# First version of a raw five-engine kernel: FP8 cross-product with gated residual, then a double-LayerNorm BitNet feed-forward block

A Trainium2 kernel in raw Bass, reviewed for correctness before it was run.

## The reference

~~~python
import numpy as np
import jax
import jax.numpy as jnp
def _softmax(x, axis=-1):
    return jax.nn.softmax(x, axis=axis)
def _gelu(x):
    return jax.nn.gelu(x, approximate=True)
def _silu(x):
    return jax.nn.silu(x)
def _sigmoid(x):
    return jax.nn.sigmoid(x)
def _layernorm(x, axis=-1, eps=1e-05):
    m = jnp.mean(x, axis=axis, keepdims=True)
    v = jnp.var(x, axis=axis, keepdims=True)
    return (x - m) / jnp.sqrt(v + eps)
def _scatter_add(tgt, idx, src, axis=0):
    return tgt.at[idx].add(src)
def _segment_sum(src, seg, n):
    return jax.ops.segment_sum(src, seg, n)
kernel_name = 'mk_flamingo_gated_d1_seqx_r8_c087d7'
def setup_inputs(seed: int=0):
    np.random.seed(seed)
    _w = jnp.asarray
    def _rec_inputs():
        import jax
        import jax.numpy as jnp
        _rk = jax.random.key(seed)
        x = -0.000125 + 0.9999 * jax.random.normal(jax.random.fold_in(_rk, 1), (4, 256, 256), jnp.float32)
        _lenS = 256 - jax.random.randint(jax.random.fold_in(_rk, 7), (4,), 0, max(1, 256 // 4) + 1, jnp.int32)
        _lenS2 = 256 - jax.random.randint(jax.random.fold_in(_rk, 8), (4,), 0, max(1, 256 // 4) + 1, jnp.int32)
        _ctx_2048P = jax.random.normal(jax.random.fold_in(_rk, 11), (4, 16, 256), jnp.float32)
        _ctx_2048c = jax.random.dirichlet(jax.random.fold_in(_rk, 511), 0.3 * jnp.ones((16,), jnp.float32), (4, 256))
        _ctx_2048t = jnp.einsum('bsk,bkd->bsd', _ctx_2048c, _ctx_2048P)
        _ctx_2048t = _ctx_2048t * jax.lax.rsqrt(jnp.mean(jnp.square(_ctx_2048t)) + 1e-12) * 0.953939
        ctx_2048 = -0.00010331 + 0.999899 * (_ctx_2048t + 0.3 * jax.random.normal(jax.random.fold_in(_rk, 611), (4, 256, 256), jnp.float32))
        _validS = jnp.arange(256)[None, :] < _lenS[:, None]
        _validS2 = jnp.arange(256)[None, :] < _lenS2[:, None]
        _causal = jnp.tril(jnp.ones((256, 256), dtype=bool))
        mask_Bx1xS2_ff0 = jnp.where(jnp.ones((4, 1, 256), dtype=bool), 0.0, -1000000000.0).astype(jnp.float32)
        _g = jax.random.normal(jax.random.fold_in(_rk, 9001), (2, 1), jnp.float32)
        _g = jnp.sign(_g) * jnp.maximum(jnp.abs(_g), 1.0) + (_g == 0) * 1.0
        g_xattn = _g[0]
        g_ffn = _g[1]
        return (x, ctx_2048, mask_Bx1xS2_ff0, g_xattn, g_ffn)
    x, ctx_2048, mask_Bx1xS2_ff0, g_xattn, g_ffn = _rec_inputs()
    def _L0_xattn_setup():
        import jax, jax.numpy as jnp
        import numpy as np
        FP8_E4M3_MAX = 448.0
        EPS = 1e-12
        def _fp8_quant_dequant(x):
            amax = jnp.max(jnp.abs(x))
            scale = FP8_E4M3_MAX / jnp.maximum(amax, EPS)
            q = jnp.clip(x * scale, -FP8_E4M3_MAX, FP8_E4M3_MAX).astype(jnp.float8_e4m3fn)
            return q.astype(jnp.float32) / scale
        key = jax.random.key(seed)
        k1, k2 = jax.random.split(key)
        B, M, K, N = (32, 64, 256, 256)
        inp = jax.random.normal(k1, (B, M, K), dtype=jnp.float32)
        weight = jax.random.normal(k2, (B, K, N), dtype=jnp.float32)
        bias = jnp.zeros((B, 1, N), dtype=jnp.float32)
        return {'input': inp, 'weight': weight, 'bias': bias}
    _L0_xattn_all = _L0_xattn_setup()
    _L0_xattn_in = {k: v for k, v in _L0_xattn_all.items() if k in ()}
    del _L0_xattn_all
    def _L0_ffn_setup():
        import jax, jax.numpy as jnp
        import numpy as np
        EPS_LN = 1e-05
        EPS_ACT = 1e-05
        EPS_W = 1e-08
        def _layer_norm(x):
            mu = jnp.mean(x, axis=-1, keepdims=True)
            xc = x - mu
            var = jnp.mean(xc * xc, axis=-1, keepdims=True)
            return xc * jax.lax.rsqrt(var + EPS_LN)
        def _activation_quant(x):
            scale = 127.0 / jnp.clip(jnp.max(jnp.abs(x), axis=-1, keepdims=True), EPS_ACT)
            return jnp.clip(jnp.round(x * scale), -128, 127) / scale
        def _weight_quant(w):
            scale = jnp.clip(jnp.mean(jnp.abs(w)), EPS_W)
            return jnp.clip(jnp.round(w / scale), -1, 1) * scale
        def _bitlinear(x, w, b):
            xn = _layer_norm(x)
            xq = _activation_quant(xn)
            wq = _weight_quant(w)
            return jnp.einsum('bsd,fd->bsf', xq, wq) + b
        key = jax.random.key(seed)
        k1, k2, k3, k4, k5 = jax.random.split(key, 5)
        d_model, d_ff = (256, 1024)
        B, S = (4, 256)
        x = jax.random.normal(k1, (B, S, d_model), dtype=jnp.float32)
        lim1 = 1.0 / np.sqrt(d_model)
        lim2 = 1.0 / np.sqrt(d_ff)
        w1 = jax.random.uniform(k2, (d_ff, d_model), jnp.float32, -lim1, lim1)
        b1 = jax.random.uniform(k3, (d_ff,), jnp.float32, -lim1, lim1)
        w2 = jax.random.uniform(k4, (d_model, d_ff), jnp.float32, -lim2, lim2)
        b2 = jax.random.uniform(k5, (d_model,), jnp.float32, -lim2, lim2)
        return {'x': x, 'w1': w1, 'b1': b1, 'w2': w2, 'b2': b2}
    _L0_ffn_all = _L0_ffn_setup()
    _L0_ffn_in = {k: v for k, v in _L0_ffn_all.items() if k in ('w1', 'b1', 'w2', 'b2')}
    del _L0_ffn_all
    return {'x': x, 'ctx_2048': ctx_2048, 'mask_Bx1xS2_ff0': mask_Bx1xS2_ff0, 'g_xattn': g_xattn, 'g_ffn': g_ffn, 'L0_ffn_w1': _L0_ffn_in['w1'], 'L0_ffn_b1': _L0_ffn_in['b1'], 'L0_ffn_w2': _L0_ffn_in['w2'], 'L0_ffn_b2': _L0_ffn_in['b2']}
def reference(x, ctx_2048, mask_Bx1xS2_ff0, g_xattn, g_ffn, L0_ffn_w1, L0_ffn_b1, L0_ffn_w2, L0_ffn_b2):
    import jax
    import jax.numpy as jnp
    def _L0_xattn_ref(input, weight, bias):
        import jax, jax.numpy as jnp
        import numpy as np
        FP8_E4M3_MAX = 448.0
        EPS = 1e-12
        def _fp8_quant_dequant(x):
            amax = jnp.max(jnp.abs(x))
            scale = FP8_E4M3_MAX / jnp.maximum(amax, EPS)
            q = jnp.clip(x * scale, -FP8_E4M3_MAX, FP8_E4M3_MAX).astype(jnp.float8_e4m3fn)
            return q.astype(jnp.float32) / scale
        x_dq = _fp8_quant_dequant(input)
        w_dq = _fp8_quant_dequant(weight)
        out = jnp.einsum('bmk,bkn->bmn', x_dq, w_dq)
        out = out + bias
        return out
    def _L0_ffn_ref(x, w1, b1, w2, b2):
        import jax, jax.numpy as jnp
        import numpy as np
        EPS_LN = 1e-05
        EPS_ACT = 1e-05
        EPS_W = 1e-08
        def _layer_norm(x):
            mu = jnp.mean(x, axis=-1, keepdims=True)
            xc = x - mu
            var = jnp.mean(xc * xc, axis=-1, keepdims=True)
            return xc * jax.lax.rsqrt(var + EPS_LN)
        def _activation_quant(x):
            scale = 127.0 / jnp.clip(jnp.max(jnp.abs(x), axis=-1, keepdims=True), EPS_ACT)
            return jnp.clip(jnp.round(x * scale), -128, 127) / scale
        def _weight_quant(w):
            scale = jnp.clip(jnp.mean(jnp.abs(w)), EPS_W)
            return jnp.clip(jnp.round(w / scale), -1, 1) * scale
        def _bitlinear(x, w, b):
            xn = _layer_norm(x)
            xq = _activation_quant(xn)
            wq = _weight_quant(w)
            return jnp.einsum('bsd,fd->bsf', xq, wq) + b
        h = _bitlinear(x, w1, b1)
        h = jax.nn.gelu(h, approximate=False)
        return _bitlinear(h, w2, b2)
    x = x + jnp.tanh(g_xattn[0]) * _L0_xattn_ref(_layernorm(x, axis=-1), ctx_2048, mask_Bx1xS2_ff0)
    x = x + jnp.tanh(g_ffn[0]) * _L0_ffn_ref(_layernorm(x, axis=-1), L0_ffn_w1, L0_ffn_b1, L0_ffn_w2, L0_ffn_b2)
    return x
_drawn_inputs = setup_inputs
def setup_inputs(seed=0):
    import zlib
    import numpy as np
    out = dict(_drawn_inputs(seed))
    spreads = {}
    factors = {'L0_ffn_b1': 8.0, 'L0_ffn_b2': 35.991}
    for name, (base, spread) in spreads.items():
        noise = np.random.default_rng([zlib.crc32(name.encode()), seed]).standard_normal(out[name].shape)
        drawn = base * np.exp(spread * noise) if base else spread * noise
        out[name] = jnp.asarray(drawn.astype(out[name].dtype))
    for name, factor in factors.items():
        out[name] = (out[name] * factor).astype(out[name].dtype)
    return out
~~~

## The kernel

A first version; none has passed the check yet.

The kernel computes both gated residual branches in one launch on five hand-synchronised engines. FP8 e4m3 rounding is emulated in fp32: a constant built from each value's exponent is added and then subtracted, and the negated quantised operands go to bf16 matmuls. The two consecutive LayerNorms collapse into one scale, int8 rounding leaves an fp16 number in the low half of an fp32 word, and ternary weights are transposed as positive minus negative parts. Batches are pipelined so that the first product of one batch overlaps the feed-forward of the batch before it.

~~~python
from contextlib import ExitStack
import concourse.bass as bass
from concourse import mybir
ALU = mybir.AluOpType
ACT = mybir.ActivationFunctionType
AX = mybir.AxisListType
F32 = mybir.dt.float32
BF16 = mybir.dt.bfloat16
F16 = mybir.dt.float16
I32 = mybir.dt.int32
P = 128
FP8_MAX = 448.0
FP8_EPS = 1e-12
EPS = 1e-5
EPS_ACT = 1e-5
EPS_W = 1e-8
Q_MAX = 127.0
ROUND = float(2**23 + 0x6600)
HALF_OFF = 1536.0
EXP_BITS = 0x7F800000
MANT_HALF = 0x00400000
UP = float(2**20)
LEAST = 1.5 * 2.0**14
def gated_fp8_bitnet(nc, x, ctx, mask, g_x, g_f, w1, b1, w2, b2, out):
    B, S, D = x.shape
    F = w1.shape[0]
    J = S // P
    KD = D // P
    KF = F // P
    T = B * J
    NB = 512
    NH = F // NB
    W_BLOCKS = NB // P
    W_TURNS = KF * KD // W_BLOCKS
    x_rows = x.rearrange("b (p j) d -> b p j d", j=J)
    out_rows = out.rearrange("b (p j) d -> b p j d", j=J)
    ctx_rows = ctx.rearrange("b (k p) n -> b p k n", p=P)
    w1_rows = w1.rearrange("(c p) d -> p c d", p=P)
    w2_rows = w2.rearrange("(c p) f -> p c f", p=P)
    with ExitStack() as es:
        def sb(name, shape, dt=F32):
            return es.enter_context(nc.sbuf_tensor(name, shape, dt))
        def pb(name, shape, dt=F32):
            return es.enter_context(nc.psum_tensor(name, shape, dt))
        def sem(name):
            return es.enter_context(nc.semaphore(name))
        x_sb = sb("x_sb", [P, B, J, D])
        ctx_sb = sb("ctx_sb", [P, B, KD, D])
        w1_sb = sb("w1_sb", [P, KF, D])
        w2_sb = sb("w2_sb", [P, KD, F])
        mask_sb = sb("mask_sb", [P, B, D])
        gates = sb("gates", [P, 2])
        b1_row = sb("b1_row", [1, F])
        b2_sb = sb("b2_sb", [P, D])
        ident_f = sb("ident_f", [P, P])
        ident_b = sb("ident_b", [P, P], BF16)
        nident_b = sb("nident_b", [P, P], BF16)
        ident_h = sb("ident_h", [P, P], F16)
        ones_f = sb("ones_f", [P, P])
        minus_half = sb("minus_half", [P, J])
        off_col = sb("off_col", [P, 1])
        x_stats = sb("x_stats", [P, B, J, 6])
        x_mv = sb("x_mv", [P, B, J, 2])
        x_rstd = sb("x_rstd", [P, B, J])
        x_ve = sb("x_ve", [P, B, J])
        x_nm = sb("x_nm", [P, B, J])
        x_nb = sb("x_nb", [P, B, J])
        xn = sb("xn", [P, B, J, D])
        part_max = sb("part_max", [P, 2, B])
        part_max2 = sb("part_max2", [P, 2])
        amax2 = sb("amax2", [2, 1])
        amax_diag = sb("amax_diag", [2, 2])
        amax = sb("amax", [P, 2])
        amax_inv = sb("amax_inv", [P, 2])
        fscale = sb("fscale", [P, 2])
        fscale_up = sb("fscale_up", [P, 2])
        tanh_g = sb("tanh_g", [P, 2])
        amax_prod = sb("amax_prod", [P, 1])
        coef = sb("coef", [P, 1])
        w_abs = sb("w_abs", [P, 2, 2])
        w_scale = sb("w_scale", [P, 2])
        w_sum = sb("w_sum", [P, 2])
        w_thr = sb("w_thr", [P, 2])
        w_nthr = sb("w_nthr", [P, 2])
        w_127 = sb("w_127", [P, 2])
        w2_gate = sb("w2_gate", [P, 1])
        junk = sb("junk", [P, F], BF16)
        w_pos = sb("w_pos", [P, 2, KF * D], BF16)
        w_neg = sb("w_neg", [P, 2, KF * D], BF16)
        w1T = sb("w1T", [P, KD, F], BF16)
        w2T = sb("w2T", [P, KF, D], BF16)
        b2_gate = sb("b2_gate", [P, D])
        mask_gate = sb("mask_gate", [P, B, D])
        v = sb("v", [P, 2, 2, J * D])
        v_exp = sb("v_exp", [P, 2, J * D])
        v_big = sb("v_big", [P, 2, J * D])
        nq = sb("nq", [P, 2, B, J, D], BF16)
        xT = sb("xT", [P, 2, J, KD, P], BF16)
        xm = sb("xm", [P, B, J, D])
        x1 = sb("x1", [P, B, J, D])
        x1b = sb("x1b", [P, B, J, D])
        s_stats = sb("s_stats", [P, B, J, 6])
        s_mv = sb("s_mv", [P, B, J, 2])
        s_ve = sb("s_ve", [P, B, J])
        s_rr = sb("s_rr", [P, B, J])
        s_ac = sb("s_ac", [P, B, J])
        s_an = sb("s_an", [P, B, J])
        s_am = sb("s_am", [P, B, J])
        s_inv = sb("s_inv", [P, B, J])
        s_a = sb("s_a", [P, B, J])
        s_f = sb("s_f", [P, B, J])
        s_u = sb("s_u", [P, B, J])
        x1c = sb("x1c", [P, J, D])
        x1q = sb("x1q", [P, J, D])
        x1qT = sb("x1qT", [P, 2, J, KD, P], BF16)
        uT = sb("uT", [1, 2, J, P])
        h = sb("h", [P, 2, F])
        hc = sb("hc", [P, 2, F])
        hq = sb("hq", [P, 2, F])
        hqT = sb("hqT", [P, 2, KF, P], BF16)
        h_sum = sb("h_sum", [P, T])
        h_nm = sb("h_nm", [P, T])
        h_sq = sb("h_sq", [P, T])
        h_ve = sb("h_ve", [P, T])
        h_rr = sb("h_rr", [P, T])
        h_ac = sb("h_ac", [P, T])
        h_am = sb("h_am", [P, T])
        h_inv = sb("h_inv", [P, T])
        h_a = sb("h_a", [P, T])
        h_f = sb("h_f", [P, T])
        y = sb("y", [P, B, J, D])
        p_h = [pb(f"p_h{n}", [P, NH, NB]) for n in range(2)]
        p_hT = pb("p_hT", [P, KF, P], F16)
        p_T = pb("p_T", [P, NB])
        p_A = pb("p_A", [P, J, D])
        p_y = pb("p_y", [P, NB])
        p_w = [p_h[n // NH][:, n % NH, :] for n in range(2 * NH)]
        x_in = [sem(f"x_in{b}") for b in range(B)]
        ctx_in = [sem(f"ctx_in{b}") for b in range(B)]
        w1_in = [sem(f"w1_in{n}") for n in range(2)]
        w2_in = [sem(f"w2_in{n}") for n in range(2)]
        gates_in = sem("gates_in")
        mask_in = sem("mask_in")
        b1_in = sem("b1_in")
        b2_in = sem("b2_in")
        out_done = sem("out_done")
        c_pool = sem("c_pool")
        ident_done = sem("ident_done")
        half_done = sem("half_done")
        ident_copies = sem("ident_copies")
        tanh_done = sem("tanh_done")
        x_stats_done = sem("x_stats_done")
        x_mv_done = sem("x_mv_done")
        x_small = sem("x_small")
        x_nb_done = sem("x_nb_done")
        xn_done = sem("xn_done")
        part_done = sem("part_done")
        part2_done = sem("part2_done")
        amaxT_done = sem("amaxT_done")
        amax2_done = sem("amax2_done")
        diag_done = sem("diag_done")
        amaxB_done = sem("amaxB_done")
        amax_done = sem("amax_done")
        fscale_done = sem("fscale_done")
        coef_done = sem("coef_done")
        w_abs_done = sem("w_abs_done")
        w_sumB_done = sem("w_sumB_done")
        w_small = sem("w_small")
        w_thr_done = sem("w_thr_done")
        w_tern = sem("w_tern")
        wT_psum = sem("wT_psum")
        wT_done = sem("wT_done")
        mask_gated = sem("mask_gated")
        b2_gated = sem("b2_gated")
        v_done = sem("v_done")
        v_up = sem("v_up")
        v_exp_done = sem("v_exp_done")
        v_big_done = sem("v_big_done")
        nq_done = sem("nq_done")
        xT_psum = sem("xT_psum")
        xT_done = sem("xT_done")
        a_psum = sem("a_psum")
        xm_done = sem("xm_done")
        x1_done = sem("x1_done")
        x1b_done = sem("x1b_done")
        s_stats_done = sem("s_stats_done")
        s_mv_done = sem("s_mv_done")
        s_ve_done = sem("s_ve_done")
        s_rr_done = sem("s_rr_done")
        x1c_done = sem("x1c_done")
        s_ac_done = sem("s_ac_done")
        s_an_done = sem("s_an_done")
        s_am_done = sem("s_am_done")
        s_inv_done = sem("s_inv_done")
        s_a_done = sem("s_a_done")
        s_f_done = sem("s_f_done")
        s_u_done = sem("s_u_done")
        x1q_done = sem("x1q_done")
        x1qT_psum = sem("x1qT_psum")
        x1qT_done = sem("x1qT_done")
        uT_psum = sem("uT_psum")
        uT_done = sem("uT_done")
        h_psum = sem("h_psum")
        h_done = sem("h_done")
        h_nm_done = sem("h_nm_done")
        hc_done = sem("hc_done")
        h_sq_done = sem("h_sq_done")
        h_ve_done = sem("h_ve_done")
        h_rr_done = sem("h_rr_done")
        h_ac_done = sem("h_ac_done")
        h_am_done = sem("h_am_done")
        h_inv_done = sem("h_inv_done")
        h_a_done = sem("h_a_done")
        h_f_done = sem("h_f_done")
        hq_done = sem("hq_done")
        hT_psum = sem("hT_psum")
        hT_done = sem("hT_done")
        y_psum = sem("y_psum")
        y_done = sem("y_done")
        block = es.enter_context(nc.Block())
        @block.sync
        def _(sp):
            for b in range(B):
                sp.dma_start(x_sb[:, b], x_rows[b]).then_inc(x_in[b], 16)
            for b in range(B):
                sp.dma_start(ctx_sb[:, b], ctx_rows[b]).then_inc(ctx_in[b], 16)
            for n in range(2):
                c = KF // 2
                sp.dma_start(w1_sb[:, n * c:(n + 1) * c], w1_rows[:, n * c:(n + 1) * c]).then_inc(w1_in[n], 16)
            for n in range(2):
                sp.dma_start(w2_sb[:, n:n + 1], w2_rows[:, n:n + 1]).then_inc(w2_in[n], 16)
            for b in range(B):
                sp.wait_ge(y_done, J * (b + 1))
                sp.dma_start(out_rows[b], y[:, b]).then_inc(out_done, 16)
            sp.wait_ge(out_done, 16 * B)
        @block.gpsimd
        def _(pool):
            pool.memset(ident_f[:, :], 0.0).then_inc(c_pool, 1)
            pool.memset(minus_half[:, :], -0.5).then_inc(half_done, 1)
            pool.memset(off_col[:, :], -HALF_OFF).then_inc(half_done, 1)
            pool.memset(ones_f[:, :], 1.0).then_inc(half_done, 1)
            pool.wait_ge(c_pool, 1)
            pool.affine_select(out=ident_f[:, :], in_=ident_f[:, :], compare_op=ALU.not_equal, fill=1.0,
                               base=0, pattern=[[-1, P]], channel_multiplier=1).then_inc(ident_done, 1)
            pool.wait_ge(half_done, 1)
            for b in range(B):
                pool.wait_ge(x_mv_done, J * (b + 1))
                pool.tensor_scalar(x_ve[:, b], x_mv[:, b, :, 1], EPS, None, ALU.add).then_inc(x_small, 1)
                pool.tensor_scalar(x_nm[:, b], x_mv[:, b, :, 0], -1.0, None, ALU.mult).then_inc(x_small, 1)
                pool.wait_ge(x_small, 3 * b + 1)
                pool.tensor_tensor(x_rstd[:, b], x_ve[:, b], minus_half[:, :], ALU.pow).then_inc(x_small, 1)
                pool.wait_ge(x_small, 3 * b + 3)
                pool.tensor_tensor(x_nb[:, b], x_nm[:, b], x_rstd[:, b], ALU.mult).then_inc(x_nb_done, 1)
            pool.wait_ge(tanh_done, 1)
            pool.wait_ge(mask_in, 16)
            pool.tensor_scalar(mask_gate[:, :, :], mask_sb[:, :, :], tanh_g[:, 0:1], None, ALU.mult).then_inc(mask_gated, 1)
            pool.wait_ge(b2_in, 16)
            pool.tensor_scalar(b2_gate[:, :], b2_sb[:, :], tanh_g[:, 1:2], None, ALU.mult).then_inc(b2_gated, 1)
            def residual_in(b):
                pool.wait_ge(mask_gated, 1)
                for j in range(J):
                    pool.tensor_tensor(xm[:, b, j], x_sb[:, b, j], mask_gate[:, b], ALU.add).then_inc(xm_done, 1)
            def norm_rows(b):
                pool.wait_ge(s_mv_done, J * (b + 1))
                pool.tensor_scalar(s_ve[:, b], s_mv[:, b, :, 1], 1.0 + EPS, EPS * EPS, ALU.mult, ALU.add)\
                    .then_inc(s_ve_done, 1)
                pool.wait_ge(s_ve_done, b + 1)
                pool.tensor_tensor(s_rr[:, b], s_ve[:, b], minus_half[:, :], ALU.pow).then_inc(s_rr_done, 1)
            def residual_out(b):
                pool.wait_ge(x1_done, b + 1)
                pool.wait_ge(b2_gated, 1)
                for j in range(J):
                    pool.tensor_tensor(x1b[:, b, j], x1[:, b, j], b2_gate[:, :], ALU.add).then_inc(x1b_done, 1)
            def hidden_rows(t):
                pool.wait_ge(h_sq_done, t + 1)
                pool.tensor_scalar(h_ve[:, t:t + 1], h_sq[:, t:t + 1], 1.0 / F, EPS, ALU.mult, ALU.add)\
                    .then_inc(h_ve_done, 1)
                pool.wait_ge(h_ve_done, t + 1)
                pool.tensor_tensor(h_rr[:, t:t + 1], h_ve[:, t:t + 1], minus_half[:, 0:1], ALU.pow)\
                    .then_inc(h_rr_done, 1)
            def hidden_round(t):
                pool.wait_ge(h_a_done, t + 1)
                if t >= 2:
                    pool.wait_ge(hT_psum, t - 1)
                pool.tensor_scalar(hq[:, t % 2], hc[:, t % 2], h_a[:, t:t + 1], ROUND, ALU.mult, ALU.add)\
                    .then_inc(hq_done, 1)
            for b in range(B):
                residual_in(b)
            norm_rows(0)
            residual_out(0)
            for t in range(T):
                hidden_rows(t)
                hidden_round(t)
                if t % J == 0 and t // J + 1 < B:
                    norm_rows(t // J + 1)
                    residual_out(t // J + 1)
        @block.scalar
        def _(act):
            act.dma_start(gates[:, 0:1], g_x.partition_broadcast(P)).then_inc(gates_in, 16)
            act.dma_start(gates[:, 1:2], g_f.partition_broadcast(P)).then_inc(gates_in, 16)
            act.dma_start(mask_sb[:, :, :], mask.rearrange("b o n -> (o b) n").partition_broadcast(P)).then_inc(mask_in, 16)
            act.dma_start(b1_row[:, :], b1.rearrange("(o f) -> o f", o=1)).then_inc(b1_in, 16)
            act.dma_start(b2_sb[:, :], b2.partition_broadcast(P)).then_inc(b2_in, 16)
            act.wait_ge(gates_in, 32)
            nc.scalar.activation(tanh_g[:, :], gates[:, :], ACT.Tanh).then_inc(tanh_done, 1)
            for b in range(B):
                act.wait_ge(x_nb_done, b + 1)
                act.wait_ge(x_small, 3 * b + 3)
                for j in range(J):
                    nc.scalar.activation(xn[:, b, j], x_sb[:, b, j], ACT.Identity, bias=x_nb[:, b, j:j + 1],
                                         scale=x_rstd[:, b, j:j + 1]).then_inc(xn_done, 1)
            for m, (w, w_in) in enumerate(((w1_sb, w1_in), (w2_sb, w2_in))):
                flat = w[:, :, :].rearrange("p c n -> p (c n)")
                for n in range(2):
                    act.wait_ge(w_in[n], 16)
                    if m + n:
                        act.wait_ge(w_abs_done, 2 * m + n)
                    nc.scalar.activation(junk[:, :], flat[:, n * F:(n + 1) * F], ACT.Abs,
                                         accum_out=w_abs[:, m, n:n + 1]).then_inc(w_abs_done, 1)
            def weights_out(m):
                for n in range(W_TURNS):
                    k = m * W_TURNS + n
                    act.wait_ge(wT_psum, k + 1)
                    if m == 0:
                        dst = w1T[:, n // NH, (n % NH) * NB:(n % NH + 1) * NB]
                    else:
                        c = W_BLOCKS // KD
                        dst = w2T[:, n * c:(n + 1) * c, :].rearrange("p c n -> p (c n)")
                    nc.scalar.activation(dst, p_w[k % len(p_w)], ACT.Copy).then_inc(wT_done, 1)
            def scaled(b):
                act.wait_ge(fscale_done, 1)
                for m, src in ((0, xn), (1, ctx_sb)):
                    k = 2 * b + m
                    if b >= 2:
                        act.wait_ge(v_big_done, k - 3)
                    nc.scalar.activation(v[:, b % 2, m], src[:, b].rearrange("p j d -> p (j d)"), ACT.Copy,
                                         scale=fscale[:, m:m + 1]).then_inc(v_done, 1)
            def xT_out(b):
                act.wait_ge(xT_psum, b + 1)
                if b >= 2:
                    act.wait_ge(a_psum, b - 1)
                nc.scalar.activation(xT[:, b % 2].rearrange("p j k s -> p (j k s)"),
                                     p_T[:, 0:J * KD * P // 2].bitcast(BF16), ACT.Copy).then_inc(xT_done, 1)
            def uT_out(b):
                act.wait_ge(uT_psum, b + 1)
                nc.scalar.activation(uT[0:1, b % 2].rearrange("p j s -> p (j s)"), p_T[0:1, NB // 2:NB // 2 + J * P],
                                     ACT.Copy).then_inc(uT_done, 1)
            def gelu(t):
                act.wait_ge(h_psum, t + 1)
                if t >= 2:
                    act.wait_ge(hc_done, t - 1)
                nc.scalar.activation(h[:, t % 2], p_h[t % 2][:, :, :].rearrange("p a n -> p (a n)"), ACT.Gelu,
                                     scale=s_f[:, t // J, t % J:t % J + 1],
                                     accum_out=h_sum[:, t:t + 1]).then_inc(h_done, 1)
            def centre(t):
                act.wait_ge(h_done, t + 1)
                nc.scalar.mul(h_nm[:, t:t + 1], h_sum[:, t:t + 1], -1.0 / F).then_inc(h_nm_done, 1)
            def squares(t):
                act.wait_ge(h_nm_done, t + 1)
                if t >= 1:
                    act.wait_ge(h_sq_done, t)
                nc.scalar.activation(junk[:, :], h[:, t % 2], ACT.Square, bias=h_nm[:, t:t + 1],
                                     accum_out=h_sq[:, t:t + 1]).then_inc(h_sq_done, 1)
            def hT_out(t):
                act.wait_ge(hT_psum, t + 1)
                if t >= 2:
                    act.wait_ge(y_psum, t - 1)
                nc.scalar.activation(hqT[:, t % 2].rearrange("p c s -> p (c s)"),
                                     p_hT[:, :, :].rearrange("p c s -> p (c s)"), ACT.Identity,
                                     bias=off_col[:, 0:1]).then_inc(hT_done, 1)
            act.wait_ge(half_done, 2)
            scaled(0)
            weights_out(0)
            xT_out(0)
            weights_out(1)
            scaled(1)
            uT_out(0)
            for t in range(T):
                gelu(t)
                centre(t)
                squares(t)
                b = t // J + 1
                if t % J == 0 and b < B:
                    xT_out(b)
                    if b + 1 < B:
                        scaled(b + 1)
                hT_out(t)
                if t % J == 0 and b < B:
                    uT_out(b)
        @block.vector
        def _(dve):
            V = nc.vector
            dve.wait_ge(ident_done, 1)
            V.tensor_copy(ident_b[:, :], ident_f[:, :]).then_inc(ident_copies, 1)
            V.tensor_copy(ident_h[:, :], ident_f[:, :]).then_inc(ident_copies, 1)
            V.tensor_scalar(nident_b[:, :], ident_f[:, :], -1.0, None, ALU.mult).then_inc(ident_copies, 1)
            for b in range(B):
                dve.wait_ge(x_in[b], 16)
                for j in range(J):
                    V.bn_stats(x_stats[:, b, j], x_sb[:, b, j]).then_inc(x_stats_done, 1)
                for j in range(J):
                    dve.wait_ge(x_stats_done, J * b + j + 1)
                    V.bn_aggr(x_mv[:, b, j], x_stats[:, b, j]).then_inc(x_mv_done, 1)
            for b in range(B):
                dve.wait_ge(xn_done, J * (b + 1))
                V.tensor_reduce(part_max[:, 0, b:b + 1], xn[:, b], AX.XY, ALU.max,
                                apply_absolute_value=True).then_inc(part_done, 1)
                dve.wait_ge(ctx_in[b], 16)
                V.tensor_reduce(part_max[:, 1, b:b + 1], ctx_sb[:, b], AX.XY, ALU.max,
                                apply_absolute_value=True).then_inc(part_done, 1)
            dve.wait_ge(part_done, 2 * B)
            V.tensor_reduce(part_max2[:, :], part_max[:, :, :], AX.X, ALU.max).then_inc(part2_done, 1)
            dve.wait_ge(amaxT_done, 1)
            V.tensor_reduce(amax2[:, :], p_A[0:2, 0, 0:P], AX.X, ALU.max).then_inc(amax2_done, 1)
            dve.wait_ge(amax2_done, 1)
            V.tensor_scalar(amax_diag[:, :], ident_f[0:2, 0:2], amax2[:, 0:1], None, ALU.mult).then_inc(diag_done, 1)
            dve.wait_ge(amaxB_done, 1)
            V.tensor_scalar(amax[:, :], p_A[:, 0, 0:2], FP8_EPS, None, ALU.max).then_inc(amax_done, 1)
            dve.wait_ge(amax_done, 1)
            V.reciprocal(amax_inv[:, :], amax[:, :]).then_inc(amax_done, 1)
            dve.wait_ge(amax_done, 2)
            V.tensor_scalar(fscale[:, :], amax_inv[:, :], FP8_MAX, None, ALU.mult).then_inc(fscale_done, 1)
            V.tensor_scalar(fscale_up[:, :], amax_inv[:, :], FP8_MAX, UP, ALU.mult, ALU.mult).then_inc(fscale_done, 1)
            V.tensor_tensor(amax_prod[:, :], amax[:, 0:1], amax[:, 1:2], ALU.mult).then_inc(amax_done, 1)
            dve.wait_ge(amax_done, 3)
            dve.wait_ge(tanh_done, 1)
            V.scalar_tensor_tensor(out=coef[:, :], in0=amax_prod[:, :], scalar=1.0 / (FP8_MAX * FP8_MAX),
                                   in1=tanh_g[:, 0:1], op0=ALU.mult, op1=ALU.mult).then_inc(coef_done, 1)
            def fp8(b):
                for m, src in ((0, xn), (1, ctx_sb)):
                    k = 2 * b + m
                    dve.wait_ge(fscale_done, 2)
                    V.tensor_scalar(v_exp[:, m], src[:, b].rearrange("p j d -> p (j d)"), fscale_up[:, m:m + 1],
                                    None, ALU.mult).then_inc(v_up, 1)
                    dve.wait_ge(v_up, k + 1)
                    bits = v_exp[:, m].bitcast(I32)
                    V.tensor_scalar(bits, bits, EXP_BITS, MANT_HALF, ALU.bitwise_and, ALU.bitwise_or)\
                        .then_inc(v_exp_done, 1)
                    dve.wait_ge(v_exp_done, k + 1)
                    dve.wait_ge(v_done, k + 1)
                    V.scalar_tensor_tensor(out=v_big[:, m], in0=v_exp[:, m], scalar=LEAST, in1=v[:, b % 2, m],
                                           op0=ALU.max, op1=ALU.add).then_inc(v_big_done, 1)
                    dve.wait_ge(v_big_done, k + 1)
                    V.scalar_tensor_tensor(out=nq[:, m, b].rearrange("p j d -> p (j d)"), in0=v_exp[:, m],
                                           scalar=LEAST, in1=v_big[:, m],
                                           op0=ALU.max, op1=ALU.subtract).then_inc(nq_done, 1)
            def first_residual(b):
                dve.wait_ge(a_psum, b + 1)
                dve.wait_ge(coef_done, 1)
                dve.wait_ge(xm_done, J * (b + 1))
                V.scalar_tensor_tensor(out=x1[:, b].rearrange("p j d -> p (j d)"),
                                       in0=p_A[:, :, :].rearrange("p j d -> p (j d)"), scalar=coef[:, 0:1],
                                       in1=xm[:, b].rearrange("p j d -> p (j d)"),
                                       op0=ALU.mult, op1=ALU.add).then_inc(x1_done, 1)
                dve.wait_ge(x1_done, b + 1)
                for j in range(J):
                    V.bn_stats(s_stats[:, b, j], x1[:, b, j]).then_inc(s_stats_done, 1)
                for j in range(J):
                    dve.wait_ge(s_stats_done, J * b + j + 1)
                    V.bn_aggr(s_mv[:, b, j], s_stats[:, b, j]).then_inc(s_mv_done, 1)
                for j in range(J):
                    dve.wait_ge(s_mv_done, J * b + j + 1)
                    V.tensor_scalar(x1c[:, j], x1[:, b, j], s_mv[:, b, j, 0:1], None, ALU.subtract)\
                        .then_inc(x1c_done, 1)
                dve.wait_ge(x1c_done, J * (b + 1))
                V.tensor_reduce(s_ac[:, b], x1c[:, :, :], AX.X, ALU.max, apply_absolute_value=True)\
                    .then_inc(s_ac_done, 1)
                dve.wait_ge(s_ac_done, b + 1)
                dve.wait_ge(s_rr_done, b + 1)
                V.tensor_tensor(s_an[:, b], s_ac[:, b], s_rr[:, b], ALU.mult).then_inc(s_an_done, 1)
                dve.wait_ge(s_an_done, b + 1)
                V.tensor_scalar(s_am[:, b], s_an[:, b], EPS_ACT, None, ALU.max).then_inc(s_am_done, 1)
                dve.wait_ge(s_am_done, b + 1)
                V.reciprocal(s_inv[:, b], s_am[:, b]).then_inc(s_inv_done, 1)
                dve.wait_ge(w_thr_done, 1)
                V.tensor_scalar(s_f[:, b], s_am[:, b], w_127[:, 0:1], None, ALU.mult).then_inc(s_f_done, 1)
                dve.wait_ge(s_inv_done, b + 1)
                V.scalar_tensor_tensor(out=s_a[:, b], in0=s_inv[:, b], scalar=Q_MAX, in1=s_rr[:, b],
                                       op0=ALU.mult, op1=ALU.mult).then_inc(s_a_done, 1)
                dve.wait_ge(s_f_done, b + 1)
                V.reciprocal(s_u[:, b], s_f[:, b]).then_inc(s_u_done, 1)
                dve.wait_ge(s_a_done, b + 1)
                if b >= 1:
                    dve.wait_ge(x1qT_psum, b)
                for j in range(J):
                    V.tensor_scalar(x1q[:, j], x1c[:, j], s_a[:, b, j:j + 1], ROUND, ALU.mult, ALU.add)\
                        .then_inc(x1q_done, 1)
            def x1qT_out(b):
                dve.wait_ge(x1qT_psum, b + 1)
                if b >= 2:
                    dve.wait_ge(h_psum, J * (b - 1))
                V.tensor_scalar(x1qT[:, b % 2].rearrange("p j k s -> p (j k s)"),
                                p_T[:, 0:J * KD * P // 2].bitcast(F16), -HALF_OFF, None, ALU.add)\
                    .then_inc(x1qT_done, 1)
            def hidden(t):
                dve.wait_ge(h_nm_done, t + 1)
                if t >= 2:
                    dve.wait_ge(hq_done, t - 1)
                V.tensor_scalar(hc[:, t % 2], h[:, t % 2], h_nm[:, t:t + 1], None, ALU.add).then_inc(hc_done, 1)
                dve.wait_ge(hc_done, t + 1)
                V.tensor_reduce(h_ac[:, t:t + 1], hc[:, t % 2], AX.X, ALU.max, apply_absolute_value=True)\
                    .then_inc(h_ac_done, 1)
            def hidden_scale(t):
                dve.wait_ge(h_ac_done, t + 1)
                dve.wait_ge(h_rr_done, t + 1)
                V.tensor_scalar(h_am[:, t:t + 1], h_ac[:, t:t + 1], h_rr[:, t:t + 1], EPS_ACT, ALU.mult, ALU.max)\
                    .then_inc(h_am_done, 1)
                dve.wait_ge(h_am_done, t + 1)
                V.reciprocal(h_inv[:, t:t + 1], h_am[:, t:t + 1]).then_inc(h_inv_done, 1)
                V.tensor_scalar(h_f[:, t:t + 1], h_am[:, t:t + 1], w2_gate[:, 0:1], None, ALU.mult).then_inc(h_f_done, 1)
                dve.wait_ge(h_inv_done, t + 1)
                V.tensor_scalar(h_a[:, t:t + 1], h_inv[:, t:t + 1], Q_MAX, h_rr[:, t:t + 1], ALU.mult, ALU.mult)\
                    .then_inc(h_a_done, 1)
            def second_residual(t):
                b, j = t // J, t % J
                dve.wait_ge(y_psum, t + 1)
                dve.wait_ge(h_f_done, t + 1)
                dve.wait_ge(x1b_done, t + 1)
                V.scalar_tensor_tensor(out=y[:, b, j], in0=p_y[:, 0:D], scalar=h_f[:, t:t + 1], in1=x1b[:, b, j],
                                       op0=ALU.mult, op1=ALU.add).then_inc(y_done, 1)
            fp8(0)
            dve.wait_ge(w_sumB_done, 1)
            V.tensor_reduce(w_sum[:, :], p_y[:, 0:4].rearrange("p (m n) -> p m n", n=2), AX.X, ALU.add).then_inc(w_small, 1)
            dve.wait_ge(w_small, 1)
            V.tensor_scalar(w_scale[:, :], w_sum[:, :], 1.0 / (F * D), EPS_W, ALU.mult, ALU.max).then_inc(w_small, 1)
            dve.wait_ge(w_small, 2)
            V.tensor_scalar(w_thr[:, :], w_scale[:, :], 0.5, None, ALU.mult).then_inc(w_small, 1)
            V.tensor_scalar(w_nthr[:, :], w_scale[:, :], -0.5, None, ALU.mult).then_inc(w_small, 1)
            V.tensor_scalar(w_127[:, :], w_scale[:, :], 1.0 / Q_MAX, None, ALU.mult).then_inc(w_thr_done, 1)
            dve.wait_ge(w_thr_done, 1)
            V.tensor_scalar(w2_gate[:, :], w_127[:, 1:2], tanh_g[:, 1:2], None, ALU.mult).then_inc(w_small, 1)
            dve.wait_ge(w_small, 5)
            for m, w in enumerate((w1_sb, w2_sb)):
                flat = w[:, :, :].rearrange("p c n -> p (c n)")
                V.tensor_scalar(w_pos[:, m], flat, w_thr[:, m:m + 1], None, ALU.is_gt).then_inc(w_tern, 1)
                V.tensor_scalar(w_neg[:, m], flat, w_nthr[:, m:m + 1], None, ALU.is_lt).then_inc(w_tern, 1)
            first_residual(0)
            x1qT_out(0)
            fp8(1)
            for t in range(T):
                hidden(t)
                b = t // J + 1
                if t >= 1:
                    second_residual(t - 1)
                hidden_scale(t)
                if t % J == 0 and b + 1 < B:
                    fp8(b + 1)
                if t % J == 0 and b < B:
                    first_residual(b)
                    x1qT_out(b)
            second_residual(T - 1)
        @block.tensor
        def _(pe):
            M = nc.tensor
            pe.wait_ge(ident_done, 1)
            pe.wait_ge(part2_done, 1)
            M.transpose(p_A[0:2, 0, 0:P], part_max2[:, :], ident_f[:, :]).then_inc(amaxT_done, 1)
            pe.wait_ge(half_done, 3)
            pe.wait_ge(diag_done, 1)
            M.matmul(p_A[:, 0, 0:2], ones_f[0:2, :], amax_diag[:, :], start=True, stop=True).then_inc(amaxB_done, 1)
            pe.wait_ge(w_abs_done, 4)
            M.matmul(p_y[:, 0:4], ones_f[:, :], w_abs[:, :, :].rearrange("p m n -> p (m n)"),
                     start=True, stop=True).then_inc(w_sumB_done, 1)
            pe.wait_ge(ident_copies, 3)
            def weights(m):
                pe.wait_ge(w_tern, 2 * m + 2)
                for n in range(W_TURNS):
                    k = m * W_TURNS + n
                    if k >= len(p_w):
                        pe.wait_ge(wT_done, k - len(p_w) + 1)
                    for i in range(W_BLOCKS):
                        if m == 0:
                            kd, c = n // NH, (n % NH) * W_BLOCKS + i
                            at = c * D + kd * P
                        else:
                            c, kd = n * W_BLOCKS // KD + i // KD, i % KD
                            at = kd * F + c * P
                        dst = p_w[k % len(p_w)][:, i * P:(i + 1) * P]
                        M.matmul(dst, w_pos[:, m, at:at + P], ident_b[:, :], start=True, stop=False)
                        mm = M.matmul(dst, w_neg[:, m, at:at + P], nident_b[:, :], start=False, stop=True)
                    mm.then_inc(wT_psum, 1)
            def first_product(b):
                pe.wait_ge(nq_done, 2 * b + 2)
                if b >= 1:
                    pe.wait_ge(x1qT_done, b)
                    pe.wait_ge(uT_done, b)
                pT = p_T[:, 0:J * KD * P // 2].bitcast(BF16).rearrange("p (j k s) -> p j k s", j=J, k=KD)
                for j in range(J):
                    for k in range(KD):
                        mm = M.transpose(pT[:, j, k], nq[:, 0, b, j, k * P:(k + 1) * P], ident_b[:, :])
                mm.then_inc(xT_psum, 1)
                pe.wait_ge(xT_done, b + 1)
                if b >= 1:
                    pe.wait_ge(x1_done, b)
                else:
                    pe.wait_ge(amax_done, 1)
                for j in range(J):
                    for k in range(KD):
                        mm = M.matmul(p_A[:, j], xT[:, b % 2, j, k], nq[:, 1, b, k], start=(k == 0), stop=(k == KD - 1))
                mm.then_inc(a_psum, 1)
            def second_in(b):
                pe.wait_ge(x1q_done, J * (b + 1))
                pT = p_T[:, 0:J * KD * P // 2].bitcast(F16).rearrange("p (j k s) -> p j k s", j=J, k=KD)
                low = x1q[:, :, :].bitcast(F16).rearrange("p j (d e) -> p j d e", e=2)
                for j in range(J):
                    for k in range(KD):
                        mm = M.transpose(pT[:, j, k], low[:, j, k * P:(k + 1) * P, 0], ident_h[:, :])
                mm.then_inc(x1qT_psum, 1)
                pe.wait_ge(s_u_done, b + 1)
                pe.wait_ge(x1qT_done, b + 1)
                for j in range(J):
                    mm = M.transpose(p_T[0:1, NB // 2 + j * P:NB // 2 + (j + 1) * P], s_u[:, b, j:j + 1], ident_f[:, :])
                mm.then_inc(uT_psum, 1)
            def hidden_product(t):
                b, j = t // J, t % J
                pe.wait_ge(uT_done, b + 1)
                pe.wait_ge(x1qT_done, b + 1)
                if t >= 2:
                    pe.wait_ge(h_done, t - 1)
                for n in range(NH):
                    cols = slice(n * NB, (n + 1) * NB)
                    M.matmul(p_h[t % 2][:, n], uT[0:1, b % 2, j], b1_row[0:1, cols], start=True, stop=False)
                    for k in range(KD):
                        mm = M.matmul(p_h[t % 2][:, n], x1qT[:, b % 2, j, k], w1T[:, k, cols],
                                      start=False, stop=(k == KD - 1))
                mm.then_inc(h_psum, 1)
            def hidden_T(t):
                pe.wait_ge(hq_done, t + 1)
                if t >= 1:
                    pe.wait_ge(hT_done, t)
                low = hq[:, t % 2].bitcast(F16).rearrange("p (f e) -> p f e", e=2)
                for c in range(KF):
                    mm = M.transpose(p_hT[:, c], low[:, c * P:(c + 1) * P, 0], ident_h[:, :])
                mm.then_inc(hT_psum, 1)
            def out_product(t):
                pe.wait_ge(hT_done, t + 1)
                if t >= 1:
                    pe.wait_ge(y_done, t)
                for c in range(KF):
                    mm = M.matmul(p_y[:, 0:D], hqT[:, t % 2, c], w2T[:, c], start=(c == 0), stop=(c == KF - 1))
                mm.then_inc(y_psum, 1)
            weights(0)
            first_product(0)
            weights(1)
            second_in(0)
            pe.wait_ge(wT_done, 2 * W_TURNS)
            pe.wait_ge(b1_in, 16)
            hidden_product(0)
            hidden_product(1)
            for t in range(T):
                b = t // J + 1
                if t % J == 0 and b < B:
                    first_product(b)
                if t % J == J - 1 and b < B:
                    hidden_product(t + 1)
                hidden_T(t)
                out_product(t)
                if t % J == 0 and b < B:
                    second_in(b)
                if t % J == J - 1 and b < B:
                    hidden_product(t + 2)
_INS = ['x', 'ctx_2048', 'mask_Bx1xS2_ff0', 'g_xattn', 'g_ffn', 'L0_ffn_w1', 'L0_ffn_b1', 'L0_ffn_w2', 'L0_ffn_b2']
_OUTS = [((4, 256, 256), 'float32')]
def kernel(**inputs):
    import numpy as _np
    import concourse.bacc as _bacc
    from concourse import mybir as _mybir
    from concourse.bass_utils import run_bass_kernel_spmd as _run
    nc = _bacc.Bacc("TRN2", target_bir_lowering=False, num_devices=1)
    arrays, args = {}, []
    for name in _INS:
        a = _np.ascontiguousarray(inputs[name])
        arrays[f"in_{name}_dram"] = a
        args.append(nc.dram_tensor(f"in_{name}_dram", a.shape, _mybir.dt.from_np(a.dtype), kind="ExternalInput").ap())
    for i, (shape, dtype) in enumerate(_OUTS):
        dt = _mybir.dt.from_np(_np.dtype(dtype))
        args.append(nc.dram_tensor(f"out_{i}_dram", shape, dt, kind="ExternalOutput").ap())
    gated_fp8_bitnet(nc, *args)
    r = _run(nc, [arrays], core_ids=[0])
    got = tuple(r.results[0][f"out_{i}_dram"] for i in range(len(_OUTS)))
    return got[0]
~~~

## The check

The check is the build for the chip, then a run in the instruction-level simulator with its race detector on. The run must end, and the outputs must be finite and agree with the reference within bounds. The ways it can end:

A. it passes
B. a data race: two accesses to the same memory (SBUF, PSUM or DRAM) that nothing orders, a PSUM bank conflict among them
C. a semaphore race: a wait that different increments can meet, or an increment or clear that is not ordered with a wait and can change what the wait sees
D. deadlock or hang: instructions wait on each other for ever, whether the build finds the cycle, the simulator stops, or the run times out
E. NaN or inf turns up in an output or on the way
F. wrong values: finite, but they differ from the reference by more than the check allows
G. a read of memory that was never written or still holds another tile's data, or an access out of bounds
H. the build refuses the kernel: no space, an operand or instruction that the hardware rules do not allow, or a check of the builder such as low-precision accumulation
I. the chip stops the program with an error

## The review, before the run

With these shapes J=2, KD=2, KF=8, T=8, W_TURNS=4.

**Space.** SBUF comes to roughly 180 KB per partition, inside the usable space. PSUM is exactly eight banks: `p_h` 2×2, then `p_hT`, `p_T`, `p_A`, `p_y`. About 90 semaphores are used.

**PSUM order.**
- `p_T` has the most users. `first_product(b)` waits `x1qT_done, b` and `uT_done, b`. `second_in` follows the `xT_done` wait, and the `s_u` transposes wait `x1qT_done, b + 1`. No reader overlaps a PE write.
- `p_A`: the amax steps alternate through `amax2_done`/`diag_done`/`amaxB_done`. Batch 0 waits `amax_done, 1`, and later batches wait `x1_done, b`.
- `p_h` doubles as `p_w`: turn k≥4 waits `wT_done, k-3`, the hidden products wait `wT_done, 8`, then `h_done, t - 1`.
- `p_y`: the weight-sum read precedes `w_tern`, which PE awaits. Later trips wait `y_done, t`. `p_hT` waits `hT_done, t`.
- Accumulation groups sharing a bank (the j halves of `p_A`, the four blocks of `p_w`) run one after another. A later `start=True` clears bits only of finished groups, which matches the PSUM page of the Trainium skill.

**SBUF reuse.**
- `v`: `v_big_done, k - 3` covers the read four turns back.
- `x1qT`: `h_psum, J * (b - 1)`. `uT` has no wait of its own, but `uT_psum` follows `x1qT_done`, which carries it.
- `h`: `hc_done, t - 1` covers DVE; the chained `h_sq_done` waits cover ACT's own read. `hc` has `hq_done`, `hq` has `hT_psum`, `hqT` has `y_psum`.
- `x1c`: the next write follows `a_psum, b + 1`, behind PE's wait on the previous `x1qT_done`.
- Same-engine read-after-write has a wait throughout (`v_up`, `v_exp_done`, `s_*_done`, `w_small` 1, 2, 5).
- Unwaited DMA reads such as Pool's `x_sb` or DVE's `w1_sb` are ordered through `x_mv_done` and `w_sumB_done`.

**Semaphores.** Each has one incrementing engine, or DMAs awaited at their total (`gates_in` 32, `out_done` 64).

**Deadlock.** Trip t=0 is the tightest. PE needs `nq_done` 4 from `fp8(1)`, which DVE issues before its loop. ACT's `xT_out(1)` follows `squares(0)`, so Pool can finish `hidden_rows(0)`. DVE's `fp8(2)` needs `scaled(2)`, whose waits of 1 and 2 are already met. `x1qT_out(1)` needs `second_in(1)`, after `out_product(0)`, which needs `hT_out(0)`; ACT reaches that. Trips 2 and 4 repeat this pattern, and 6 and 7 start no new batch.

**Numerics.**
- 1.5·2^(e+20) has ulp 2^(e-3), three mantissa bits. `LEAST` gives 2^-9, the subnormal step. Two negated factors give a positive product.
- `ROUND` has low half 0x6600 = fp16 1536 with ulp 1, so 1536+n is exact for |n|≤127, and both evacuations subtract 1536.
- Double LayerNorm: v(1+ε)+ε² is right.
- The bias row u·b1 times `s_f` restores b1.
- Ternary thresholds are strict, as ties to even at 0.5 require.
- Last-bit differences in scale may flip an occasional FP8 value, a small effect beside the output.

**Layouts.** Token row p·2+j is used for load and store alike. The w1T and w2T block indices check out. Every region read from PSUM is written first.

**Operands.** Transposes keep the input dtype. The bit operations use an int32 view with two bitwise ops. No DVE instruction reads two PSUM tensors, and Pool touches no PSUM.

**Least trusted.** The builder-facing forms: `mask.rearrange("b o n -> (o b) n")` merges a size-one dimension out of order; `bitcast` changes element width on PSUM slices; Pool runs `ALU.pow` in `tensor_tensor`; `ACT.Copy` takes a pointer scale. None is visibly illegal, but no line shown proves them.

Chances: A 0.69, B 0.06, C 0.02, D 0.02, E 0.01, F 0.07, G 0.02, H 0.10, I 0.01.

Forecast: A.

## The result

The version passed the check.

## Why

The run shows only that the kernel builds, ends, raises no race report and agrees with the reference within bounds. No earlier try and no run with a part left out is shown, so the reasons below come from reading the code. Each broken variant named is not run.

**`p_T`, one bank with three users.** Columns 0 to 255 hold the transposed FP8 values, then the transposed int8 values. Columns 256 to 511 hold the row of `s_u`.
- `first_product(b)` waits `pe.wait_ge(x1qT_done, b)` and `pe.wait_ge(uT_done, b)`, so DVE's and ACT's reads of the previous batch have ended.
- PE itself waits `xT_done, b + 1` before the products, and so before `second_in`.
- The `s_u` transposes wait `x1qT_done, b + 1`, although they write other columns. Without that wait PE could write a bank DVE is reading. The Trainium skill's PSUM page counts that as a collision even at disjoint columns.

**`p_h`, used first as `p_w`.** Eight weight turns share four banks.
- Turn k≥4 waits `wT_done, k - len(p_w) + 1`, that is 1 to 4, the copy four turns back.
- `pe.wait_ge(wT_done, 2 * W_TURNS)` drains all eight before `hidden_product(0)`. With a wait of 4 there, the w2 copies would be ordered with the hidden matmuls through `uT_done, 1`, which ACT raises after those copies in its program order.

**Reuse of two-deep buffers.**
- `v` at k=4 waits `v_big_done, k - 3`, that is 1, the reader of k=0. One less would name no reader; the order would then rest on ACT's earlier waits, such as the one in `xT_out(0)`, which ACT runs before `scaled(2)` and which needs `nq_done` 2.
- `h` waits `hc_done, t - 1`, `hc` waits `hq_done, t - 1`, and `hq` waits `hT_psum, t - 1`. Each names the other engine's reader of trip t-2.
- `junk` also passes from the weight sums to `squares(0)`, which has no wait for it at t=0. PE's `w_abs_done, 4` precedes `h_psum`, and `gelu(0)` waits for that.

**Progress.** In trip 0 ACT runs `xT_out(1)` and `scaled(2)` before `hT_out(0)`. PE likewise runs `first_product(1)` before `hidden_T(0)`. DVE issues `fp8(1)` before its loop, so `nq_done` reaches 4 without any step of the trip. Had `fp8(1)` come after `hidden_scale(0)`, the order would still be live. Had ACT run `hT_out(0)` first, PE in `first_product(1)` would wait for `xT_done` 2 while ACT waited for `hT_psum` 1: a deadlock.

**FP8 rounding.** `UP` is 2^20, so `v_exp` becomes 1.5·2^(e+20) with ulp 2^(e-3), which is three mantissa bits. `LEAST`, 1.5·2^14, has ulp 2^-9, the subnormal step. The add and the subtract are separate instructions with an fp32 tile between them, so the rounding takes place. Both operands come out negated, and the product cancels the signs.

**Int8 in the low half.** 2^23 + 0x6600 puts fp16 1536+n in the low 16 bits. For |n|≤127 that lies between 1409 and 1663, where fp16 steps by 1. Both evacuations subtract 1536. The high half (`e` index 1) would give a constant.

**Algebra.** The two LayerNorms give 1/sqrt(v(1+ε)+ε²). `s_u` is 1/`s_f`, so `s_f` restores `b1` in the GELU's input.

The evidence does not settle how close the result came to the bounds. It does not say how many FP8 or int8 values flipped through reciprocal-then-multiply, nor which orderings have slack.

## On a chip

ScalarE's table functions are not fp32-exact, as the Trainium skill's ScalarE page says, so a GELU that differs from the reference's could move some int8 roundings. Whether Pool's `ALU.pow` and its fused multiply-add with `ROUND` round on the chip as in the simulator is shown by nothing above.

## The review in hindsight

The forecast was right. The steps that decided it were the walk over `p_T`'s users, the reuse distances (`v_big_done, k - 3`, `hc_done, t - 1`) and the trip-0 trace through `xT_out(1)`, `fp8(2)` and `x1qT_out(1)`, all done with counts.

The four forms it trusted least were the merged mask dimensions, the width-changing `bitcast` on PSUM, Pool's `pow` and the pointer scale on `ACT.Copy`. The build accepted all four, and the values came out within bounds.

There are two small gaps. The review never mentions `junk`, whose hand-over from `w_abs` to `squares(0)` has no wait of its own and holds through ACT's program order and PE's `w_abs_done, 4`. It also passes over the reuse of `v_exp` and `v_big` from batch to batch, which has no wait of its own and rests on DVE's program order and on waits placed for other hand-overs. Neither would have changed the letter.

## What to carry to other kernels

When one PSUM bank serves several stages, list every engine that touches it in time order and find a wait for each hand-over, disjoint columns included, because the Trainium skill's PSUM page counts collisions per bank and quadrant. For a two-deep buffer, compute which trip's reader the wait value names. In a software pipeline over several in-order engines, trace the first steady trip on every engine side by side. For rounding by a large constant, work out the ulp at the constant and check that the sum is rounded to fp32 before the subtract.
